# A change to a kernel

A Trainium2 kernel in Tile for eight cores. Each change is traced through the code before it is run; then its result is given, and at the end why.

## The inputs

From the reference program:

~~~python
kernel_name = 'mk_vit_tower_postln_d1_tok_img768_r4_138674'
~~~

The reference program's inputs, by name, type and shape, before any split over the cores:

~~~text
x: bfloat16 [8, 3, 512, 192]
L0_tok_freq_bands: bfloat16 [6]
L0_tok_W: bfloat16 [192, 6912]
L0_attn_w_qkv: bfloat16 [576, 192]
L0_attn_b_qkv: bfloat16 [576]
L0_attn_w_proj: bfloat16 [192, 192]
L0_attn_b_proj: bfloat16 [192]
L0_ffn_gate_w: bfloat16 [8, 192]
L0_ffn_w13: bfloat16 [8, 1024, 192]
L0_ffn_w2: bfloat16 [8, 192, 512]
L0_ffn_norm_w: bfloat16 [8, 192]
~~~

## The kernel

This version passes the check below.

~~~python
import numpy as np
import concourse.bass as bass
from concourse import mybir
from concourse.kernels.custom_comms.mesh import tile_mesh_allgather_device
dt = mybir.dt
A = mybir.AluOpType
AF = mybir.ActivationFunctionType
AX = mybir.AxisListType
ET = mybir.EngineType
BF, F16, F32, I32 = dt.bfloat16, dt.float16, dt.float32, dt.int32
R8 = ("core_a", "core_b", "hbm")
ALL = [list(range(8))]
CAP = 1280.0
SLOTS = 64
SINSCALE = 6.2831845 / 65536.0
def input_shard_spec():
    return {
        "x": (R8, None, None, None),
        "L0_tok_W": (R8, None),
        "L0_ffn_w13": (R8, None, None),
        "L0_ffn_w2": (R8, None, None),
        "L0_ffn_norm_w": (R8, None),
    }
def kernel(tc, ins, outs):
    nc = tc.nc
    V, S, G, T, Y = nc.vector, nc.scalar, nc.gpsimd, nc.tensor, nc.sync
    out = outs[0]
    with tc.sbuf_pool(name="cst", bufs=1) as cst, tc.sbuf_pool(name="wk", bufs=2) as wk, \
            tc.psum_pool(name="big", bufs=2) as pbig, tc.psum_pool(name="sm", bufs=4) as psm:
        def C(shape, d, name):
            return cst.tile(shape, d, name=name)
        def W(shape, d, name, bufs=2):
            return wk.tile(shape, d, name=name, bufs=bufs)
        def SM(shape, d):
            return psm.tile(shape, d, name="sm")
        def BIG(shape=(128, 2, 512), d=F32):
            return pbig.tile(list(shape), d, name="big")
        x_s = C([128, 4, 576], BF, "x_s")
        xv = ins["x"][:, :, :, :].flatten().rearrange("(p t c) -> p t c", t=4, p=128)
        fqb = C([128, 6], BF, "fqb")
        w_s = C([96, 1536], BF, "w_s")
        w_r = C([24, 768], BF, "w_r")
        for j in range(4):
            (Y if j % 2 == 0 else S).dma_start(out=w_s[24 * j:24 * j + 24, :], in_=ins["L0_tok_W"][:, 1536 * j:1536 * j + 1536])
        S.dma_start(out=w_r[:], in_=ins["L0_tok_W"][:, 6144:6912])
        Y.dma_start(out=x_s[:, 0:2, :], in_=xv[:, 0:2, :])
        S.dma_start(out=fqb[:], in_=ins["L0_tok_freq_bands"][:].partition_broadcast(128))
        Y.dma_start(out=x_s[:, 2:4, :], in_=xv[:, 2:4, :])
        wq_s = C([96, 6, 192], BF, "wq_s")
        Y.dma_start(out=wq_s[:], in_=ins["L0_attn_w_qkv"][:, :].rearrange("(j p) c -> p j c", p=96))
        wp_s = C([96, 2, 192], BF, "wp_s")
        Y.dma_start(out=wp_s[:], in_=ins["L0_attn_w_proj"][:, :].rearrange("(j p) c -> p j c", p=96))
        idf = C([128, 128], F32, "idf")
        G.memset(idf[:], 0.0)
        G.affine_select(out=idf[:], in_=idf[:], compare_op=A.not_equal, fill=1.0, base=0, pattern=[[-1, 128]], channel_multiplier=1)
        idb = C([128, 128], BF, "idb")
        G.tensor_copy(idb[:], idf[:])
        off = C([128, 1], F32, "off")
        G.memset(off[0:64, :], 0.0)
        G.memset(off[64:128, :], 16384.0)
        qwa = C([128, 36, 32], BF, "qwa")
        qwb = C([65, 36, 32], BF, "qwb")
        hTa = C([128, 512], F16, "hTa")
        hTb = C([65, 512], F16, "hTb")
        oTa = C([128, 512], F16, "oTa")
        oTb = C([65, 512], F16, "oTb")
        fq = C([128, 6], F32, "fq")
        xT = C([128, 5, 512], BF, "xT")
        wv = w_s[:].rearrange("o (d k) -> o k d", k=12)
        wr = w_r[:].rearrange("o (d k) -> o k d", k=12)
        qkT = C([128, 2, 3, 512], F16, "qkT")
        Vt = C([128, 4, 12, 17], F16, "Vt")
        h32 = C([128, 4, 192], F32, "h32")
        wpa = C([128, 192], BF, "wpa")
        wpb = C([65, 192], BF, "wpb")
        PCS = [[0], [1, 2], [3, 4, 5]]
        mine = [C([128, 216 * len(p)], BF, f"wmine{k}") for k, p in enumerate(PCS)]
        ev = [C([128, 8, 216 * len(p)], BF, f"WT{k}") for k, p in enumerate(PCS)]
        WT = [e[:].rearrange("p r (j o) -> p r j o", o=24) for e in ev]
        WI = {i: (k, q) for k, p in enumerate(PCS) for q, i in enumerate(p)}
        dum = C([1, 1], F32, "dum")
        G.memset(dum[:], 0.0)
        deferred = []
        def x_transposes(hf):
            hs = slice(256 * hf, 256 * hf + 256)
            pa = BIG([128, 4, 256], BF)
            pb = SM([128, 256], BF)
            for tt in range(2):
                t = 2 * hf + tt
                c = slice(128 * tt, 128 * tt + 128)
                for d in range(4):
                    T.transpose(pa[:, d, c], x_s[:, t, 128 * d:128 * d + 128], idb[:])
                for s in range(2):
                    T.transpose(pb[64 * s:64 * s + 64, c], x_s[:, t, 512:576], idb[:])
            if hf == 0:
                S.copy(xT[:, 0:2, hs], pa[:, 0:2, :])
                V.tensor_copy(xT[:, 2:4, hs], pa[:, 2:4, :])
                V.tensor_copy(xT[:, 4, hs], pb[:])
            else:
                deferred.append(lambda: (V.tensor_copy(xT[:, 0:4, hs], pa[:]), V.tensor_copy(xT[:, 4, hs], pb[:])))
        def w_piece(pc):
            ps = SM([128, 9 * len(PCS[pc]), 24], BF)
            for q, i in enumerate(PCS[pc]):
                for s in range(2):
                    T.transpose(ps[:, 9 * q + 4 * s:9 * q + 4 * s + 4, :].rearrange("p j o -> p (j o)"), wv[:, 6 * s + i, :], idb[0:96, 0:96])
            for q, i in enumerate(PCS[pc]):
                for s in range(2):
                    T.transpose(ps[64 * s:64 * s + 64, 9 * q + 8, :], wr[:, 6 * s + i, :], idb[0:24, 0:24])
            if pc == 2:
                return lambda: V.tensor_copy(mine[pc][:], ps[:].rearrange("p j o -> p (j o)"))
            S.copy(mine[pc][:], ps[:].rearrange("p j o -> p (j o)"))
        def phase(hf, i, pool):
            hs = slice(256 * hf, 256 * hf + 256)
            ph = W([128, 9, 256], I32, "ph", 3)
            V.tensor_scalar(ph[:, 0:4, :], xT[:, 0:4, hs], fq[:, i:i + 1], None, A.mult)
            if not pool:
                V.tensor_scalar(ph[:, 4:8, :], xT[:, 0:4, hs], fq[:, i:i + 1], 16384.0, A.mult, A.add)
                V.tensor_scalar(ph[:, 8, :], xT[:, 4, hs], fq[:, i:i + 1], off[:, 0:1], A.mult, A.add)
            else:
                V.tensor_scalar(ph[:, 4:6, :], xT[:, 0:2, hs], fq[:, i:i + 1], 16384.0, A.mult, A.add)
                G.tensor_scalar(ph[:, 6:8, :], xT[:, 2:4, hs], fq[:, i:i + 1], 16384.0, A.mult, A.add)
                G.tensor_scalar(ph[:, 8, :], xT[:, 4, hs], fq[:, i:i + 1], off[:, 0:1], A.mult, A.add)
            return ph
        sins = []
        def sin(c, ph):
            ft = W([128, 9, 256], F16, "ft", 4)
            lo = ph[:].rearrange("p a b -> p (a b)").bitcast(dt.int16).rearrange("p (a b t) -> p a b t", t=2, b=256)[:, :, :, 0]
            if c == 0:
                parts = [(slice(0, 4), slice(0, 256)), (slice(4, 9), slice(0, 256))]
            elif c == 11:
                parts = [(slice(0, 9), slice(0, 128)), (slice(0, 9), slice(128, 256))]
            else:
                parts = [(slice(0, 9), slice(0, 256))]
            for a, b in parts:
                sins.append(S.activation(ft[:, a, b], lo[:, a, b], AF.Sin, scale=SINSCALE).ins)
            return ft
        def tok_mm(acc, i, ft):
            for tt in range(2):
                for j in range(9):
                    T.matmul(acc[:, tt, :], lhsT=ft[:, j, 128 * tt:128 * tt + 128], rhs=WT[WI[i][0]][:, :, 9 * WI[i][1] + j, :],
                             start=(i == 0 and j == 0 and tt == 0), stop=(i == 5 and j == 8), skip_group_check=True)
        def h_evac(hf, acc):
            h16 = W([128, 2, 192], F16, "h16")
            if hf == 0:
                V.tensor_copy(h16[:], acc[:])
            else:
                for tt in range(2):
                    V.tensor_copy(h16[:, tt, :], acc[:, tt, :])
            return h16
        def h_tr(hf, h16):
            hs = slice(256 * hf, 256 * hf + 256)
            ph = SM([128, 2, 256], F16)
            for tt in range(2):
                T.transpose(ph[:, 0, 128 * tt:128 * tt + 128], h16[:, tt, 0:128], idh[:])
                T.transpose(ph[0:64, 1, 128 * tt:128 * tt + 128], h16[:, tt, 128:192], idh[:])
            return lambda: (V.tensor_copy(hTa[:, hs], ph[:, 0, :]), V.tensor_copy(hTb[0:64, hs], ph[0:64, 1, :]))
        def qkv_qk(hf):
            hs = slice(256 * hf, 256 * hf + 256)
            for qd in range(3):
                ps = SM([128, 2, 256], F32)
                for w in range(2):
                    hsl = slice(12 * w + 4 * qd, 12 * w + 4 * qd + 4)
                    T.matmul(ps[:, w, :], lhsT=qwa[:, hsl, :].rearrange("p a b -> p (a b)"), rhs=hTa[:, hs], start=True, stop=False)
                    T.matmul(ps[:, w, :], lhsT=qwb[:, hsl, :].rearrange("p a b -> p (a b)"), rhs=hTb[:, hs], start=False, stop=True)
                V.tensor_copy(qkT[:, :, qd, hs], ps[:])
        def qkv_v(hf, acc):
            for tt in range(2):
                t = 2 * hf + tt
                ts = slice(128 * t, 128 * t + 128)
                ps = SM([128, 12, 17], F32)
                T.matmul(ps[:], lhsT=hTa[:, ts], rhs=qwa[:, 24:36, 0:17], start=True, stop=False)
                T.matmul(ps[:], lhsT=hTb[:, ts], rhs=qwb[:, 24:36, 0:17], start=False, stop=True)
                V.tensor_copy(Vt[:, t, :, :], ps[:])
            V.tensor_copy(h32[:, 2 * hf:2 * hf + 2, :], acc[:])
        def prep_attn():
            pa = SM([128, 36, 16], BF)
            pb = SM([64, 36, 16], BF)
            for j in range(6):
                T.transpose(pa[:, 6 * j:6 * j + 6, :].rearrange("p a b -> p (a b)"), wq_s[:, j, 0:128], idb[0:96, 0:96])
                T.transpose(pb[:, 6 * j:6 * j + 6, :].rearrange("p a b -> p (a b)"), wq_s[:, j, 128:192], idb[0:96, 0:96])
            return lambda: (V.tensor_copy(qwa[:, :, 0:16], pa[:]), V.tensor_copy(qwb[0:64, :, 0:16], pb[:]))
        def prep_proj():
            pa = SM([128, 192], BF)
            pb = SM([64, 192], BF)
            for j in range(2):
                T.transpose(pa[:, 96 * j:96 * j + 96], wp_s[:, j, 0:128], idb[0:96, 0:96])
                T.transpose(pb[:, 96 * j:96 * j + 96], wp_s[:, j, 128:192], idb[0:96, 0:96])
            return lambda: (V.tensor_copy(wpa[:], pa[:]), V.tensor_copy(wpb[0:64, :], pb[:]))
        exps = []
        groups = [(a, kp, hp) for a in range(2) for kp in range(2) for hp in range(6)]
        Sq, Pq, O = [], [], []
        def attn_s(a, kp, hp):
            qs = slice(256 * a, 256 * a + 256)
            Sx = BIG([128, 2, 2, 256])
            for kk in range(2):
                kt = 2 * kp + kk
                for j in range(2):
                    h = 2 * hp + j
                    p0 = 32 * (h % 4)
                    T.matmul(Sx[:, j, kk, :], lhsT=qkT[p0:p0 + 32, 1, h // 4, 128 * kt:128 * kt + 128],
                             rhs=qkT[p0:p0 + 32, 0, h // 4, qs], start=True, stop=True, tile_position=(p0, 0))
            return Sx
        def attn_e(Sx):
            P = W([128, 2, 2, 256], BF, "P", 4)
            with tc.issue_after(sins[-1]):
                exps.append(S.activation(P[:].rearrange("p a b c -> p (a b c)"), Sx[:].rearrange("p a b c -> p (a b c)"), AF.Exp, scale=0.25).ins)
            return P
        def attn_pv(a, kp, hp, P, O):
            for kk in range(2):
                kt = 2 * kp + kk
                for j in range(2):
                    h = 2 * hp + j
                    for qt in range(2):
                        T.matmul(O[:, qt, h, :], lhsT=P[:, j, kk, 128 * qt:128 * qt + 128], rhs=Vt[:, kt, h, 0:17],
                                 start=(kp == 0 and kk == 0 and h == 0 and qt == 0), stop=(kp == 1 and kk == 1), skip_group_check=True)
        chunks = [(0, 0), (0, 1), (1, 0), (1, 1)] + [(hf, i) for hf in range(2) for i in range(2, 6)]
        idh = C([128, 128], F16, "idh")
        G.tensor_copy(idh[:], idf[:])
        G.memset(hTb[64:65, :], 1.0)
        G.memset(oTb[64:65, :], 1.0)
        G.memset(qwa[:], 0.0)
        G.memset(qwb[:], 0.0)
        G.memset(qwb[64:65, 12:36, 16:17], 1.0)
        with tc.manual_schedule(engines={ET.PE, ET.DVE, ET.Activation, ET.Pool}):
            S.activation(dum[:], dum[:], AF.Sin)
            wrm = C([128, 512], BF, "wrm")
            V.memset(wrm[:], 0.0)
            pw0 = BIG()
            for k in range(7):
                T.matmul(pw0[:, k % 2, :], lhsT=wrm[:, 0:128], rhs=wrm[:], start=True, stop=True)
            V.tensor_scalar(fq[:], fqb[:], 65536.0, None, A.mult)
            w_piece(0)
            x_transposes(0)
            w_piece(1)
            wp2 = w_piece(2)
            phs = {0: phase(0, 0, False)}
            x_transposes(1)
            fts = {0: sin(0, phs[0])}
            phs[1] = phase(*chunks[1], False)
            wp2()
            deferred.pop()()
            accs = [SM([128, 2, 192], F32), SM([128, 2, 192], F32)]
            dl_ = {}
            def tok_step(c):
                hf, i = chunks[c]
                if c + 1 < 12:
                    fts[c + 1] = sin(c + 1, phs[c + 1])
                if c + 2 < 12:
                    phs[c + 2] = phase(*chunks[c + 2], c + 2 >= 5)
                if c == 4:
                    dl_["pw"]()
                if c == 8:
                    dl_["h16"] = h_evac(0, accs[0])
                if c == 9:
                    dl_["hq"]()
                tok_mm(accs[hf], i, fts[c])
                if c == 3:
                    dl_["pw"] = prep_attn()
                if c == 8:
                    dl_["hq"] = h_tr(0, dl_["h16"])
                if c == 9:
                    qkv_qk(0)
                if c == 10:
                    qkv_v(0, accs[0])
                    O.append(SM([128, 2, 12, 17], F32))
                    for g in range(2):
                        Sq.append(attn_s(*groups[g]))
                if c == 11:
                    for g in range(2):
                        Pq.append(attn_e(Sq[g]))
            with tc.collective(replica_groups=ALL, shared_outs=[e[:] for e in ev], sems=3) as cc:
                def send(k):
                    return cc.remote_dma_broadcast_einops(ev[k][:], mine[k][:], remote_sem=cc.sems[k], repeat="R p f -> S p R f")
                def recv(k, inc):
                    cc.wait_inc(cc.sems[k], inc, acquire=[ev[k][:]])
                i0 = send(0)
                i1 = send(1)
                recv(0, i0)
                recv(1, i1)
                i2 = send(2)
                recv(2, i2)
            Y.dma_start(out=qwb[64:65, :, 0:16], in_=ins["L0_attn_b_qkv"][:].rearrange("(a h d) -> a h d", a=1, d=16))
            Y.dma_start(out=wpb[64:65, :], in_=ins["L0_attn_b_proj"][:].unsqueeze(0))
            for c in range(12):
                tok_step(c)
            for g in range(2, 6):
                if g == 2:
                    h16 = h_evac(1, accs[1])
                Sq.append(attn_s(*groups[g]))
                if g == 2:
                    hq = h_tr(1, h16)
                    hq()
                if g == 3:
                    qkv_qk(1)
                if g == 4:
                    qkv_v(1, accs[1])
                Pq.append(attn_e(Sq[g]))
                attn_pv(*groups[g - 2], Pq[g - 2], O[0])
        g_s = C([8, 192], BF, "g_s")
        Y.dma_start(out=g_s[:], in_=ins["L0_ffn_gate_w"][:, :])
        w13_s = C([128, 8, 192], BF, "w13_s")
        ld = Y.dma_start(out=w13_s[:], in_=ins["L0_ffn_w13"][:, :, :].flatten().rearrange("(m p c) -> p m c", m=8, p=128))
        tc.add_manual_dep(ld.ins, sins[6].name, mybir.DependencyInfo(mybir.DependencyClass.Sync, mybir.DependencyReason.DATA), reason="after the W exchange")
        w2_s = C([96, 2, 512], BF, "w2_s")
        Y.dma_start(out=w2_s[:], in_=ins["L0_ffn_w2"][:, :, :].flatten().rearrange("(j p h) -> p j h", p=96, h=512))
        nwa = C([128, 1], BF, "nwa")
        nwb = C([128, 1], BF, "nwb")
        nwv = ins["L0_ffn_norm_w"][:, :].flatten().unsqueeze(1)
        Y.dma_start(out=nwa[:], in_=nwv[0:128, :])
        for k in range(2):
            Y.dma_start(out=nwb[64 * k:64 * k + 64, :], in_=nwv[128:192, :])
        pid = Y.partition_id()
        tab = np.zeros((8, 8, 8), np.float32)
        for r in range(8):
            tab[r, :r, :] = 1.0
        ltab = nc.inline_tensor(tab.reshape(8, 64))
        ltm = C([128, 8, 8], F32, "ltm")
        Y.dma_start(out=ltm[:].rearrange("p r e -> p (r e)"), in_=ltab[bass.ds(pid, 1), :].partition_broadcast(128).rearrange("p a f -> p (a f)"))
        ones = C([128, 128], BF, "ones")
        G.memset(ones[:], 1.0)
        ut = C([128, 128], BF, "ut")
        G.memset(ut[:], 1.0)
        G.affine_select(out=ut[:], in_=ut[:], compare_op=A.is_gt, fill=0.0, base=0, pattern=[[1, 128]], channel_multiplier=-1)
        uti = C([128, 128], BF, "uti")
        G.memset(uti[:], 1.0)
        G.affine_select(out=uti[:], in_=uti[:], compare_op=A.is_ge, fill=0.0, base=0, pattern=[[1, 128]], channel_multiplier=-1)
        iota = C([128, SLOTS], BF, "iota")
        G.iota(iota[:], pattern=[[1, SLOTS]], base=1, channel_multiplier=0, allow_small_or_imprecise_dtypes=True)
        gTa = C([128, 8], F32, "gTa")
        gTb = C([64, 8], F32, "gTb")
        EW = C([128, 8, 2304], F16, "EW")
        def prep_ffn():
            pa = SM([128, 8], BF)
            pb = SM([64, 8], BF)
            T.transpose(pa[:], g_s[:, 0:128], idb[0:8, 0:8])
            T.transpose(pb[:], g_s[:, 128:192], idb[0:8, 0:8])
            V.tensor_copy(gTa[:], pa[:])
            V.tensor_copy(gTb[:], pb[:])
            me = C([128, 2304], F16, "emine")
            ps = SM([128, 8, 128], BF)
            for m in range(8):
                T.transpose(ps[:, m, :], w13_s[:, m, 0:128], idb[:])
            V.tensor_scalar(me[:, 0:1024], ps[:].rearrange("p a b -> p (a b)"), nwa[:, 0:1], None, A.mult)
            ps = SM([128, 4, 128], BF)
            for m in range(8):
                p0 = 64 * (m // 4)
                T.transpose(ps[p0:p0 + 64, m % 4, :], w13_s[:, m, 128:192], idb[:])
            V.tensor_scalar(me[:, 1024:1536], ps[:].rearrange("p a b -> p (a b)"), nwb[:, 0:1], None, A.mult)
            ps = SM([128, 4, 192], BF)
            for k in range(4):
                for j in range(2):
                    T.transpose(ps[:, k, 96 * j:96 * j + 96], w2_s[:, j, 128 * k:128 * k + 128], idb[0:96, 0:96])
            V.tensor_copy(me[:, 1536:2304], ps[:].rearrange("p a b -> p (a b)"))
            tile_mesh_allgather_device(tc, EW[:], me[:], "R p f -> S p R f", replica_groups=ALL)
        def rsqrt(v, n, name):
            ti = W([128, n], I32, name + "_i")
            y = W([128, n], F32, name + "_y")
            q = W([128, n], F32, name + "_q")
            V.tensor_scalar(ti[:], v.bitcast(I32), 1, None, A.logical_shift_right)
            V.tensor_scalar(y[:].bitcast(I32), ti[:], -1.0, 1597463007.0, A.mult, A.add)
            for _ in range(2):
                V.scalar_tensor_tensor(q[:], y[:], -0.5, y[:], A.mult, A.mult)
                V.tensor_tensor(q[:], q[:], v, A.mult)
                V.scalar_tensor_tensor(y[:], q[:], 1.5, y[:], A.add, A.mult)
            return y
        x1 = C([128, 4, 192], F32, "x1")
        lg = C([128, 4, 8], F32, "lg")
        wgt = C([128, 4, 8], F32, "wgt")
        msk = C([128, 4, 10], BF, "msk")
        G.memset(msk[:], 0.0)
        z = C([128, 4, 256], F16, "z")
        Pm = W([128, 2, 8, 2 * SLOTS], F16, "ft", 4)
        zg = W([128, 2, 2, 8, 2 * SLOTS], F16, "ph", 3)
        def post_half(a, O):
            qs = slice(256 * a, 256 * a + 256)
            tl = slice(2 * a, 2 * a + 2)
            o16 = W([128, 2, 12, 16], F16, "o16")
            rec = W([128, 2, 12], F32, "rec")
            zs = W([128, 2, 12], F32, "zsum")
            V.tensor_copy(zs[:], O[:, :, :, 16])
            V.reciprocal(rec[:], zs[:])
            V.tensor_tensor(o16[:], O[:, :, :, 0:16], rec[:].unsqueeze(3).to_broadcast([128, 2, 12, 16]), A.mult)
            po = SM([128, 2, 256], F16)
            for qt in range(2):
                ov = o16[:, qt].rearrange("p h d -> p (h d)")
                T.transpose(po[:, 0, 128 * qt:128 * qt + 128], ov[:, 0:128], idh[:])
                T.transpose(po[0:64, 1, 128 * qt:128 * qt + 128], ov[:, 128:192], idh[:])
            V.tensor_copy(oTa[:, qs], po[:, 0, :])
            V.tensor_copy(oTb[0:64, qs], po[0:64, 1, :])
            yv = W([128, 2, 192], F32, "yv")
            st = W([128, 2, 6], F32, "st")
            mv = W([128, 2, 2], F32, "mv")
            ps = SM([128, 2, 192], F32)
            for qt in range(2):
                ts = slice(256 * a + 128 * qt, 256 * a + 128 * qt + 128)
                T.matmul(ps[:, qt, :], lhsT=oTa[:, ts], rhs=wpa[:], start=(qt == 0), stop=False, skip_group_check=True)
                T.matmul(ps[:, qt, :], lhsT=oTb[:, ts], rhs=wpb[:], start=False, stop=True, skip_group_check=True)
            V.tensor_tensor(yv[:], ps[:], h32[:, tl, :], A.add)
            for qt in range(2):
                V.bn_stats(st[:, qt, :], yv[:, qt, :])
            for qt in range(2):
                V.bn_aggr(mv[:, qt, :], st[:, qt, :])
            ve = W([128, 2, 2], F32, "ve")
            V.tensor_scalar(ve[:, 0, :], mv[:, :, 1], 1e-5, None, A.add)
            V.tensor_scalar(ve[:, 1, :], mv[:, :, 1], 1.0 + 0.25e-6, 0.25e-11, A.mult, A.add)
            rs = rsqrt(ve[:].rearrange("p a b -> p (a b)"), 4, "r1")
            for qt in range(2):
                t = 2 * a + qt
                V.tensor_scalar(x1[:, t, :], yv[:, qt, :], mv[:, qt, 0:1], rs[:, qt:qt + 1], A.subtract, A.mult)
            for qt in range(2):
                t = 2 * a + qt
                G.tensor_scalar(z[:, t, 0:192], yv[:, qt, :], mv[:, qt, 0:1], rs[:, 2 + qt:3 + qt], A.subtract, A.mult)
                G.tensor_copy(z[:, t, 192:256], z[:, t, 128:192])
            pl = SM([128, 2, 8], F32)
            px = SM([128, 2, 2, 128], F32)
            for qt in range(2):
                t = 2 * a + qt
                T.transpose(px[:, qt, 0, :], x1[:, t, 0:128], idf[:])
                T.transpose(px[0:64, qt, 1, :], x1[:, t, 128:192], idf[:])
            xa = W([128, 2, 128], F32, "xa")
            xb = W([64, 2, 128], F32, "xb")
            V.tensor_copy(xa[:], px[:, :, 0, :])
            V.tensor_copy(xb[:], px[0:64, :, 1, :])
            for qt in range(2):
                T.matmul(pl[:, qt, :], lhsT=xa[:, qt, :], rhs=gTa[:], start=(qt == 0), stop=False, skip_group_check=True)
                T.matmul(pl[:, qt, :], lhsT=xb[:, qt, :], rhs=gTb[:], start=False, stop=True, skip_group_check=True)
            V.tensor_copy(lg[:, tl, :], pl[:])
            m8 = W([128, 2, 8], F32, "m8")
            for qt in range(2):
                V.max(out=m8[:, qt, :], in_=lg[:, 2 * a + qt, :])
            V.tensor_tensor(msk[:, tl, 0:8], lg[:, tl, :], m8[:, :, 1:2].to_broadcast([128, 2, 8]), A.is_ge)
            pq = SM([128, 2, 8], F32)
            T.matmul(pq[:], lhsT=uti[:], rhs=msk[:, tl, 0:8], start=True, stop=True)
            sl = W([128, 2, 8], BF, "sl")
            V.tensor_tensor(sl[:], pq[:], msk[:, tl, 0:8], A.mult)
            for qt in range(2):
                V.tensor_tensor(Pm[:, a, :, SLOTS * qt:SLOTS * qt + SLOTS], iota[:].unsqueeze(1).to_broadcast([128, 8, SLOTS]), sl[:, qt, :].unsqueeze(2).to_broadcast([128, 8, SLOTS]), A.is_equal)
            for qt in range(2):
                t = 2 * a + qt
                for k in range(2):
                    pg = SM([128, 8, SLOTS], F32)
                    T.matmul(pg[:], lhsT=z[:, t, 128 * k:128 * k + 128], rhs=Pm[:, a, :, SLOTS * qt:SLOTS * qt + SLOTS], start=True, stop=True)
                    V.tensor_copy(zg[:, a, k, :, SLOTS * qt:SLOTS * qt + SLOTS], pg[:])
            mid = W([128, 2], F32, "mid")
            V.tensor_tensor(mid[:], m8[:, :, 0], m8[:, :, 1], A.add)
            dl = W([128, 2, 8], F32, "dl")
            V.scalar_tensor_tensor(dl[:], lg[:, tl, :], 2.0, mid[:].unsqueeze(2).to_broadcast([128, 2, 8]), A.mult, A.subtract)
            S.activation(dl[:], dl[:], AF.Tanh, scale=0.5)
            V.scalar_tensor_tensor(wgt[:, tl, :], dl[:], 1.0, msk[:, tl, 0:8], A.add, A.mult)
            bz = W([128, 4], F32, "bz")
            zf = zs[:].rearrange("p a h -> p (a h)")
            V.tensor_reduce(bz[:, 0:1], zf, AX.X, A.max)
            V.tensor_reduce(bz[:, 1:2], zf, AX.X, A.min)
            V.tensor_reduce(bz[:, 2:3], sl[:].rearrange("p a e -> p (a e)"), AX.X, A.max)
            V.tensor_scalar(bz[:, 0:1], bz[:, 0:1], 1e30, None, A.is_lt)
            V.tensor_scalar(bz[:, 1:2], bz[:, 1:2], 1e-30, None, A.is_gt)
            V.tensor_scalar(bz[:, 2:3], bz[:, 2:3], float(SLOTS) + 0.5, None, A.is_lt)
            V.tensor_tensor(bz[:, 0:1], bz[:, 0:1], bz[:, 1:2], A.mult)
            V.tensor_tensor(msk[:, 2 * a, 8:9], bz[:, 0:1], bz[:, 2:3], A.mult)
        cw = C([128, 4, 8], F32, "cw")
        sc1 = C([128, 4], F32, "sc1")
        allc = C([128, 8, 10], F32, "allc")
        Pw = W([128, 2, 8, 2 * SLOTS], F16, "ft", 4)
        def route():
            pc = SM([128, 10], F32)
            for t in range(4):
                T.matmul(pc[:], lhsT=ones[:], rhs=msk[:, t, :], start=(t == 0), stop=(t == 3))
            cnt = C([128, 10], F32, "cnt")
            V.tensor_copy(cnt[:], pc[:])
            tile_mesh_allgather_device(tc, allc[:], cnt[:], "R p f -> S p R f", replica_groups=ALL)
            pp = SM([128, 8], F32)
            for t in range(4):
                T.matmul(pp[:], lhsT=ut[:], rhs=msk[:, t, 0:8], start=(t == 0), stop=(t == 3))
            pos = C([128, 4, 8], F32, "pos")
            V.tensor_copy(pos[:, 0, :], pp[:])
            for t in range(3):
                V.tensor_tensor(pos[:, t + 1, :], pos[:, t, :], msk[:, t, 0:8], A.add)
            bs = C([128, 8, 8], F32, "bs")
            V.tensor_tensor(bs[:], allc[:, :, 0:8], ltm[:], A.mult)
            base = C([128, 8], F32, "base")
            V.tensor_reduce(base[:], bs[:].rearrange("p r e -> p e r"), AX.X, A.add)
            V.tensor_scalar(base[:], base[:], -1.0, CAP, A.mult, A.add)
            V.tensor_tensor(pos[:], pos[:], base[:].unsqueeze(1).to_broadcast([128, 4, 8]), A.is_lt)
            V.scalar_tensor_tensor(cw[:], pos[:], 0.5, wgt[:], A.mult, A.mult)
            V.tensor_reduce(sc1[:], cw[:], AX.X, A.add)
            V.tensor_scalar(sc1[:], sc1[:], 1.0, None, A.add)
            cwb = C([128, 4, 8], F16, "cwb")
            V.tensor_copy(cwb[:], cw[:])
            for t in range(4):
                c = slice(SLOTS * (t % 2), SLOTS * (t % 2) + SLOTS)
                V.tensor_tensor(Pw[:, t // 2, :, c], Pm[:, t // 2, :, c], cwb[:, t, :].unsqueeze(2).to_broadcast([128, 8, SLOTS]), A.mult)
        ys = W([128, 2, 8, 192], F16, "wsag", 1)
        def moe(a, after):
            for e in range(8):
                wa = EW[:, e, 0:1024].rearrange("p (m h) -> p m h", h=128)
                wb = EW[:, e, 1024:1536].rearrange("p (m h) -> p m h", h=128)
                w2 = EW[:, e, 1536:2304].rearrange("p (k d) -> p k d", d=192)
                gu = BIG([128, 2, 4, 128])
                for j in range(4):
                    for w in range(2):
                        T.matmul(gu[:, w, j, :], lhsT=wa[:, 4 * w + j, :], rhs=zg[:, a, 0, e, :], start=(j == 0), stop=False, skip_group_check=True)
                for j in range(4):
                    for w in range(2):
                        T.matmul(gu[:, w, j, :], lhsT=wb[64 * w:64 * w + 64, j, :], rhs=zg[64 * w:64 * w + 64, a, 1, e, :], start=False, stop=True, skip_group_check=True)
                sg = W([128, 4, 128], F16, "sg", 3)
                with tc.issue_after(after):
                    S.activation(sg[:], gu[:, 0], AF.Silu)
                hid = W([128, 4, 128], F16, "hid", 3)
                V.tensor_tensor(hid[:], gu[:, 1], sg[:], A.mult)
                py = SM([128, 192], F32)
                for k in range(4):
                    T.matmul(py[:], lhsT=hid[:, k, :], rhs=w2[:, k, :], start=(k == 0), stop=(k == 3))
                S.copy(ys[:, a, e, :], py[:])
        yo = C([128, 4, 192], F32, "yo")
        def final(a):
            tl = slice(2 * a, 2 * a + 2)
            pt = SM([128, 8, 128], F16)
            for e in range(8):
                T.transpose(pt[:, e, :], Pw[:, a, e, :], idh[:])
            PT = W([128, 8, 128], F16, "PT")
            V.tensor_copy(PT[:], pt[:])
            acc = BIG()
            for e in range(8):
                for tt in range(2):
                    T.matmul(acc[:, tt, 0:192], lhsT=PT[64 * tt:64 * tt + 64, e, :], rhs=ys[64 * tt:64 * tt + 64, a, e, :],
                             start=(e == 0), stop=(e == 7), skip_group_check=True)
            st = W([128, 2, 6], F32, "fst")
            mv = W([128, 2, 2], F32, "fmv")
            for tt in range(2):
                t = 2 * a + tt
                V.scalar_tensor_tensor(yo[:, t, :], x1[:, t, :], sc1[:, t:t + 1], acc[:, tt, 0:192], A.mult, A.add)
                V.bn_stats(st[:, tt, :], yo[:, t, :])
            for tt in range(2):
                V.bn_aggr(mv[:, tt, :], st[:, tt, :])
            ve = W([128, 2], F32, "fve")
            V.tensor_scalar(ve[:], mv[:, :, 1], 1e-5, None, A.add)
            rs = rsqrt(ve[:], 2, "rf")
            ob = W([128, 384], BF, "ob")
            for tt in range(2):
                t = 2 * a + tt
                V.tensor_scalar(ob[:, 192 * tt:192 * tt + 192], yo[:, t, :], mv[:, tt, 0:1], rs[:, tt:tt + 1], A.subtract, A.mult)
            ag = W([128, 8, 384], BF, "ph", 3)
            tile_mesh_allgather_device(tc, ag[:], ob[:], "R p f -> S p R f", replica_groups=ALL)
            ov = out[:, :, :].rearrange("r (p t) c -> p r (t c)", t=4)
            Y.dma_start(out=ov[:, :, 384 * a:384 * a + 384], in_=ag[:])
        O.append(SM([128, 2, 12, 17], F32))
        for g in range(6, 24):
            Sq.append(attn_s(*groups[g]))
            attn_pv(*groups[g - 2], Pq[g - 2], O[groups[g - 2][0]])
            Pq.append(attn_e(Sq[g]))
            if g == 6:
                prep_ffn()
            if g == 7:
                prep_proj()()
        for g in (22, 23):
            attn_pv(*groups[g], Pq[g], O[1])
        post_half(0, O[0])
        post_half(1, O[1])
        route()
        moe(0, exps[-1])
        final(0)
        moe(1, exps[-1])
        final(1)
~~~

## The check

Each version is built for the chip and then run in the instruction-level simulator with its race detector on. The run must end, and the outputs must be finite and agree with the reference within bounds. A version can fail by a data race, a semaphore race, a deadlock, NaN or inf, wrong values, a read of memory that it has not written, or a refusal by the build. The simulator fills memory that was never written with NaN and refuses most reads of bytes that still belong to an earlier tile. Tile gives a tile its slot at its first write; tiles of one tag take their slots in the order in which the code first writes them, while other ready work may be reordered; a deadlock over slots is found when the kernel is built.

## Change 1, to the kernel above

~~~diff
--- before.py
+++ after.py
@@ -69,7 +69,7 @@
         wv = w_s[:].rearrange("o (d k) -> o k d", k=12)
         wr = w_r[:].rearrange("o (d k) -> o k d", k=12)
         qkT = C([128, 2, 3, 512], F16, "qkT")
-        Vt = C([128, 4, 12, 17], F16, "Vt")
+        Vt = C([128, 4, 12, 32], F16, "Vt")
         h32 = C([128, 4, 192], F32, "h32")
         wpa = C([128, 192], BF, "wpa")
         wpb = C([65, 192], BF, "wpb")
@@ -170,7 +170,7 @@
                 ps = SM([128, 12, 17], F32)
                 T.matmul(ps[:], lhsT=hTa[:, ts], rhs=qwa[:, 24:36, 0:17], start=True, stop=False)
                 T.matmul(ps[:], lhsT=hTb[:, ts], rhs=qwb[:, 24:36, 0:17], start=False, stop=True)
-                V.tensor_copy(Vt[:, t, :, :], ps[:])
+                V.tensor_copy(Vt[:, t, :, 0:17], ps[:])
             V.tensor_copy(h32[:, 2 * hf:2 * hf + 2, :], acc[:])
         def prep_attn():
             pa = SM([128, 36, 16], BF)
@@ -201,24 +201,28 @@
                              rhs=qkT[p0:p0 + 32, 0, h // 4, qs], start=True, stop=True, tile_position=(p0, 0))
             return Sx
         def attn_e(Sx):
-            P = W([128, 2, 2, 256], BF, "P", 4)
+            P = W([128, 2, 2, 256], BF, "P", 6)
             with tc.issue_after(sins[-1]):
                 exps.append(S.activation(P[:].rearrange("p a b c -> p (a b c)"), Sx[:].rearrange("p a b c -> p (a b c)"), AF.Exp, scale=0.25).ins)
             return P
-        def attn_pv(a, kp, hp, P, O):
+        def new_o():
+            return SM([128, 2, 256], F32), SM([128, 256], F32)
+        def attn_pv(g):
+            a, kp, hp = groups[g]
+            qd = hp // 2
             for kk in range(2):
                 kt = 2 * kp + kk
-                for j in range(2):
-                    h = 2 * hp + j
-                    for qt in range(2):
-                        T.matmul(O[:, qt, h, :], lhsT=P[:, j, kk, 128 * qt:128 * qt + 128], rhs=Vt[:, kt, h, 0:17],
-                                 start=(kp == 0 and kk == 0 and h == 0 and qt == 0), stop=(kp == 1 and kk == 1), skip_group_check=True)
-        chunks = [(0, 0), (0, 1), (1, 0), (1, 1)] + [(hf, i) for hf in range(2) for i in range(2, 6)]
+                for j in range(4):
+                    o = O[a][0][32 * j:32 * j + 32, qd, :] if qd < 2 else O[a][1][32 * j:32 * j + 32, :]
+                    T.matmul(o, lhsT=Vt[:, kt, 4 * qd + j, :], rhs=Pq[g + j // 2][:, j % 2, kk, :],
+                             start=(kp == 0 and kk == 0 and qd != 1), stop=(kp == 1 and kk == 1), skip_group_check=True, tile_position=(0, 32 * j))
+        chunks = [(hf, i) for hf in range(2) for i in range(6)]
         idh = C([128, 128], F16, "idh")
         G.tensor_copy(idh[:], idf[:])
         G.memset(hTb[64:65, :], 1.0)
         G.memset(oTb[64:65, :], 1.0)
         G.memset(qwa[:], 0.0)
+        G.memset(Vt[:], 0.0)
         G.memset(qwb[:], 0.0)
         G.memset(qwb[64:65, 12:36, 16:17], 1.0)
         with tc.manual_schedule(engines={ET.PE, ET.DVE, ET.Activation, ET.Pool}):
@@ -247,22 +251,21 @@
                     fts[c + 1] = sin(c + 1, phs[c + 1])
                 if c + 2 < 12:
                     phs[c + 2] = phase(*chunks[c + 2], c + 2 >= 5)
-                if c == 4:
+                if c == 2:
                     dl_["pw"]()
+                if c == 7:
+                    dl_["h16"] = h_evac(0, accs[0])
                 if c == 8:
-                    dl_["h16"] = h_evac(0, accs[0])
-                if c == 9:
                     dl_["hq"]()
                 tok_mm(accs[hf], i, fts[c])
-                if c == 3:
+                if c == 0:
                     dl_["pw"] = prep_attn()
+                if c == 7:
+                    dl_["hq"] = h_tr(0, dl_["h16"])
                 if c == 8:
-                    dl_["hq"] = h_tr(0, dl_["h16"])
+                    qkv_qk(0)
                 if c == 9:
-                    qkv_qk(0)
-                if c == 10:
                     qkv_v(0, accs[0])
-                    O.append(SM([128, 2, 12, 17], F32))
                     for g in range(2):
                         Sq.append(attn_s(*groups[g]))
                 if c == 11:
@@ -283,6 +286,7 @@
             Y.dma_start(out=wpb[64:65, :], in_=ins["L0_attn_b_proj"][:].unsqueeze(0))
             for c in range(12):
                 tok_step(c)
+            O.append(new_o())
             for g in range(2, 6):
                 if g == 2:
                     h16 = h_evac(1, accs[1])
@@ -295,7 +299,8 @@
                 if g == 4:
                     qkv_v(1, accs[1])
                 Pq.append(attn_e(Sq[g]))
-                attn_pv(*groups[g - 2], Pq[g - 2], O[0])
+                if g % 2 == 1:
+                    attn_pv(g - 3)
         g_s = C([8, 192], BF, "g_s")
         Y.dma_start(out=g_s[:], in_=ins["L0_ffn_gate_w"][:, :])
         w13_s = C([128, 8, 192], BF, "w13_s")
@@ -336,7 +341,7 @@
             T.transpose(pb[:], g_s[:, 128:192], idb[0:8, 0:8])
             V.tensor_copy(gTa[:], pa[:])
             V.tensor_copy(gTb[:], pb[:])
-            me = C([128, 2304], F16, "emine")
+            me = W([128, 2304], F16, "ft", 4)
             ps = SM([128, 8, 128], BF)
             for m in range(8):
                 T.transpose(ps[:, m, :], w13_s[:, m, 0:128], idb[:])
@@ -377,9 +382,16 @@
             o16 = W([128, 2, 12, 16], F16, "o16")
             rec = W([128, 2, 12], F32, "rec")
             zs = W([128, 2, 12], F32, "zsum")
-            V.tensor_copy(zs[:], O[:, :, :, 16])
+            oU = W([128, 3, 256], F16, "oU")
+            V.tensor_copy(oU[:, 0:2, :], O[0][:])
+            V.tensor_copy(oU[:, 2, :], O[1][:])
+            pt = SM([128, 2, 12, 32], F16)
+            for qt in range(2):
+                for qd in range(3):
+                    T.transpose(pt[:, qt, 4 * qd:4 * qd + 4, :].rearrange("p h d -> p (h d)"), oU[:, qd, 128 * qt:128 * qt + 128], idh[:])
+            V.tensor_copy(zs[:], pt[:, :, :, 16])
             V.reciprocal(rec[:], zs[:])
-            V.tensor_tensor(o16[:], O[:, :, :, 0:16], rec[:].unsqueeze(3).to_broadcast([128, 2, 12, 16]), A.mult)
+            V.tensor_tensor(o16[:], pt[:, :, :, 0:16], rec[:].unsqueeze(3).to_broadcast([128, 2, 12, 16]), A.mult)
             po = SM([128, 2, 256], F16)
             for qt in range(2):
                 ov = o16[:, qt].rearrange("p h d -> p (h d)")
@@ -448,15 +460,16 @@
             S.activation(dl[:], dl[:], AF.Tanh, scale=0.5)
             V.scalar_tensor_tensor(wgt[:, tl, :], dl[:], 1.0, msk[:, tl, 0:8], A.add, A.mult)
             bz = W([128, 4], F32, "bz")
-            zf = zs[:].rearrange("p a h -> p (a h)")
-            V.tensor_reduce(bz[:, 0:1], zf, AX.X, A.max)
-            V.tensor_reduce(bz[:, 1:2], zf, AX.X, A.min)
-            V.tensor_reduce(bz[:, 2:3], sl[:].rearrange("p a e -> p (a e)"), AX.X, A.max)
-            V.tensor_scalar(bz[:, 0:1], bz[:, 0:1], 1e30, None, A.is_lt)
-            V.tensor_scalar(bz[:, 1:2], bz[:, 1:2], 1e-30, None, A.is_gt)
-            V.tensor_scalar(bz[:, 2:3], bz[:, 2:3], float(SLOTS) + 0.5, None, A.is_lt)
-            V.tensor_tensor(bz[:, 0:1], bz[:, 0:1], bz[:, 1:2], A.mult)
-            V.tensor_tensor(msk[:, 2 * a, 8:9], bz[:, 0:1], bz[:, 2:3], A.mult)
+            V.tensor_reduce(bz[:, 0:1], oU[:].rearrange("p a b -> p (a b)"), AX.X, A.max)
+            V.tensor_reduce(bz[:, 1:2], oU[:].rearrange("p a b -> p (a b)"), AX.X, A.min)
+            V.tensor_reduce(bz[:, 2:3], zs[:].rearrange("p a h -> p (a h)"), AX.X, A.min)
+            V.tensor_reduce(bz[:, 3:4], sl[:].rearrange("p a e -> p (a e)"), AX.X, A.max)
+            V.tensor_scalar(bz[:, 0:1], bz[:, 0:1], 6e4, None, A.is_lt)
+            V.tensor_scalar(bz[:, 1:2], bz[:, 1:2], -6e4, None, A.is_gt)
+            V.tensor_scalar(bz[:, 2:3], bz[:, 2:3], 0.0625, None, A.is_gt)
+            V.tensor_scalar(bz[:, 3:4], bz[:, 3:4], float(SLOTS) + 0.5, None, A.is_lt)
+            V.tensor_tensor(bz[:, 0:2], bz[:, 0:2], bz[:, 2:4], A.mult)
+            V.tensor_tensor(msk[:, 2 * a, 8:9], bz[:, 0:1], bz[:, 1:2], A.mult)
         cw = C([128, 4, 8], F32, "cw")
         sc1 = C([128, 4], F32, "sc1")
         allc = C([128, 8, 10], F32, "allc")
@@ -543,17 +556,18 @@
             tile_mesh_allgather_device(tc, ag[:], ob[:], "R p f -> S p R f", replica_groups=ALL)
             ov = out[:, :, :].rearrange("r (p t) c -> p r (t c)", t=4)
             Y.dma_start(out=ov[:, :, 384 * a:384 * a + 384], in_=ag[:])
-        O.append(SM([128, 2, 12, 17], F32))
         for g in range(6, 24):
             Sq.append(attn_s(*groups[g]))
-            attn_pv(*groups[g - 2], Pq[g - 2], O[groups[g - 2][0]])
+            if g == 14:
+                O.append(new_o())
+            if g % 2 == 0:
+                attn_pv(g - 2)
             Pq.append(attn_e(Sq[g]))
             if g == 6:
                 prep_ffn()
             if g == 7:
                 prep_proj()()
-        for g in (22, 23):
-            attn_pv(*groups[g], Pq[g], O[1])
+        attn_pv(22)
         post_half(0, O[0])
         post_half(1, O[1])
         route()
~~~

### Trace

1. Hunks in order.
 - `Vt` grows to [128,4,12,32] F16 and its copy writes columns 0:17.
 - Tag "P" goes from 4 to 6 slots.
 - `new_o` allocates two "sm" tiles: [128,2,256] F32 (2048 B) and [128,256] F32.
 - `attn_pv(g)` now emits O transposed, with `Vt` stationary and a column tile per head.
 - `chunks` becomes half-major, and `G.memset(Vt[:], 0.0)` is added.
 - The `tok_step` indices for prep, evac, qkv and S move; the O allocation moves behind the loop.
 - PV runs on every second g.
 - `me` moves to tag "ft".
 - `post_half` copies O to `oU`, transposes into `pt`, and reads `zs` and `o16` from there.
 - The `bz` guard is rebuilt.
 - The second O is allocated at g == 14, with a tail `attn_pv(22)`.

2. `Vt`: the memset covers all 32 columns before the manual block, and `V.tensor_copy(Vt[:, t, :, 0:17], ps[:])` follows on DVE. Pool to DVE is a tracked WAW. Columns 17:32 stay 0, so the stationary [128,32] is fully written.

3. PV operands. lhsT `Vt[:, kt, 4*qd+j, :]` is [K=128, M=32]; rhs `Pq[...][:, j%2, kk, :]` is [128,256] BF. F16 against BF was already mixed before (lhsT P BF, rhs Vt F16). The output is partitions 32j..32j+31, 256 columns, with tile position (0,32j), matching the output's start partition. For qd = hp//2 with hp even, g=0 gives heads 0..3 from Pq[0] (heads 0,1) and Pq[1] (heads 2,3): j//2 picks the tile and j%2 the head. Correct.

4. Accumulation flags. Tile 0 holds qd 0 and 1 in one bank; qd 0 has start at kp=0, kk=0 on each quadrant j, clearing that bank × quadrant. qd 1 never starts: its first matmul finds clear bits and overwrites, provided qd 0's start came earlier. Order is g=0 (qd 0), g=2 (qd 1), g=4 (qd 2, own bank, start). At g=0 kk=1 start is False and accumulates. Quadrants are separate, so j's start leaves other quadrants alone. Different column tiles share a bank legally and the row tile is always 0. This closes through the zero-region rule in the Trainium skill's PSUM page.

5. Pairing of trips. The first loop, g=2..5: g=3 calls `attn_pv(0)` after Pq[3] is appended, reading Pq[0], Pq[1]; g=5 calls attn_pv(2). Then g=6 calls attn_pv(4), reading Pq[4], Pq[5], both present; g=22 calls attn_pv(20); the tail is attn_pv(22). All even g from 0 to 22 are covered. For a=1, g starts at 12 and attn_pv(12) runs at g=14, where `O.append(new_o())` comes just before. `O[a]` exists.

6. P slots: 6. At g=3 live are Pq 0..3. At g=5, Pq[5] is written before attn_pv(2): live 2..5. At g=8, Pq[6] and Pq[7]; attn_pv(6) precedes Pq[8]. At most 4 live, so no cycle.

7. "big" slots: two, each 4096 B, 2 banks. Sq[0] and Sq[1] are allocated at c=9, and their exps come at c=11 after the sins. At g=2, Sq[2] waits for exp of Sq[0], issued at c=11. `attn_e` uses `issue_after(sins[-1])`; sins are all emitted by c=10, whose branch emits sin(11). Same ACT queue, in order.

8. "sm" slots: four, one bank each. Before the loop: pieces 0,1,2 and two `pb` tiles, then `accs` two. accs[0] is first written at c=0. Slots come at first write. At c=0, `dl_["pw"] = prep_attn()` takes pa and pb: with accs[0] that is 3 live. accs[1] is first written at c=6. prep's evacuation is at c=2. pa is 36*16*2=1152 B, fitting a bank. Does the order of first writes now conflict with the order of tile() calls? accs[1] was allocated before pa yet is written later; slots follow first write, so this is harmless. Under the old order the same pattern held with c=2 against c=3.

9. Remaining "sm" use. c=6: accs[1] written; live 2. c=7: h_evac(0) reads accs[0] after c=5 completes i=5; h_tr's ph takes a third. c=8: `hq` evacuates ph, then tok_mm, then qkv_qk(0) with three ps tiles through the two free slots, each evacuated by DVE behind its matmuls. c=9: qkv_v(0) with two ps, then h32 copy frees accs[0]. After c=9 only accs[1] is live. attn_s(0), attn_s(1) use queries 0:256 and keys kt 0,1, i.e. tokens 0:256, from qkv_qk(0). Good.

10. O tiles written first at g=3 (attn_pv(0): tile 0 only) and g=5 or 6 (tile 1 by attn_pv(4) at g=6). Between: g=2 h_evac(1), `hq` ph one slot; g=3 qkv_qk(1) three ps, with accs[1] live: accs[1], ps, ps, ps. Each ps is evacuated on DVE directly, so slots return. Then O tile 0 takes one: live accs[1], O0. g=4: qkv_v(1) two ps and the accs[1] copy. g=4's and g=5's S for kp=0 read keys 0:256 only. Then only O0 is live.

11. At g=6: attn_pv(4) writes O1 tile, live 2. prep_ffn: pa, pb evacuated, then ps tiles one by one with two free slots. g=7 prep_proj takes two, then evacuates. g=14: attn_pv(12) writes a second O tile 0, g=18's attn_pv(16) writes its tile 1: now 4 of 4 are live until post_half(0). Does anything after g=18 need "sm" before O[0] is freed? attn_s uses BIG, so no. post_half(0) first emits the DVE copies of O[0][0] and O[0][1] into `oU`, freeing two slots, and only then writes `pt`. Closed by `V.tensor_copy(oU[:, 2, :], O[1][:])`.

12. post_half(0) with O[1] holding two slots: two remain. pt (2*12*32*2=1536 B), freed after o16; po; ps; then pl and px: px first written by transposes, pl later after px is copied. pq, pg singles. Two suffice even with pl plus px. A deadlock over slots does not arise.

13. "ft" now carries `me` (4608 B, equal to 9*256*2=4608) between the 12 sins and Pm, Pw. First-write order: ft 0..11, me at g=6, Pm in post_half, Pw in route. `Pm = W(...)` and `Pw` are 4096 B each. me is read by the remote broadcast of the allgather; its release rests on tracked waits within the helper, whose body is omitted. Four slots: me, Pm, Pw plus one spare, so even an unreleased me does not block: slots rotate over ft 8..11, all freed by c=11. Pm need not reuse me's slot. No local hazard; the remote writes go to EW, not to ft.

14. Chunk reorder and W arrival: c=2 now needs WT piece 2 (i=3..5) at c=3 rather than c=7, and i=2 in piece 1 at c=2. The waits are `recv(2, i2)` with `acquire=[ev[k][:]]`, so data readers wait. Emitted before the loop, on which queue is not printed. xT second half comes from `deferred.pop()()`, before phase of c=6. Phase at c=0 prefetches chunk 2: (0,2), xT half 0. "ph" has 3 slots, ft 4: unchanged distances. The manual dep `sins[6]`: sins are c=0 two parts, so index 6 is sin for c=5, emitted at c=4, whose ft slot waits tok_mm at c=1, needing piece 1 only. Is "after the W exchange" still implied? ft for c=5 reuses slot c=1; piece 2's arrival is not implied by it. `ld` is a plain load into `w13_s`, touching no exchange bytes, so this is only timing.

15. Does prep_attn at c=0 have wq_s? It is a tracked load. At c=2 its evacuation writes qwa 0:16 after the Pool memset; the bias DMA to `qwb[64:65]` is ordered by tracking.

16. oU: O values unnormalised in F16: sums of exp over 512 keys, range guarded by 6e4. oU row 32j+16 is the sum; rows 17:31 are 0. Are all 128 partitions × 3 × 256 written? qd 0,1,2, j 0..3: yes. The transpose F16 in, F16 out, 128×128 with idh, gives pt[token, h, d] with partition 32j+d to column (4qd+j)*32+d. Correct. `pt[:, :, :, 16]` is a strided PSUM read, legal for VectorE.

17. bz: columns 0..3 written; bz[:,0:2]*bz[:,2:4] then bz0*bz1. msk column 8 gets the flag; no printed consumer reads `allc[:, :, 8]`, so it cannot change output. In-place operands have identical extents. `oU` min/max are finite.

18. SBUF: Vt +4*12*15*2=1440 B, P +2*2048=4096 B, oU 2*1536=3072 B, emine −4608 B: net about +4000 B. Large existing tiles: EW 36864, ev 8*216*6*2=20736, ph 3*9216, ft 4*4608, zg inside ph 8192. With roughly 208 KiB usable, the total is taken to fit; `wsag` 6144 and ag 6144 are small.

19. Forecast weighing: the riskiest accesses are qd 1 without start, closed by qd 0's earlier start in the same bank × quadrants on the in-order PE, and the four "sm" slots full at g=18, closed by the `oU` copies. F16 rounding of O (about 5e-4 relative) could tip a near-tie in the top-2 routing, a small residual risk. No fault was found; a pass is expected.

Verdict before the run: it passes the check (chance of passing: 80 in 100).

### Result

The version passed the check.

## Why change 1 passed

A near version read memory that it had not written, or went out of bounds:

~~~text
concourse.bass_interp.WorkerFailure: Worker process crashed during simulation: 1 (exit code 1), 2 (exit code 1), 3 (exit code 1), 4 (exit code 1), 5 (exit code 1), 6 (exit code 1), 7 (exit code 1), 8 (exit code 1)
Worker 1 raised RuntimeError: Attempt to read data for psum tensor sm_613 (id: 21) accessed memory that's potentially conflicting with
- sm_637 (line 35, id: 26)
(The other workers' errors are in this exception's `raised`, and on stderr.)
~~~

From that version to this one:

~~~diff
--- before.py
+++ after.py
@@ -70,5 +70,5 @@
         wr = w_r[:].rearrange("o (d k) -> o k d", k=12)
         qkT = C([128, 2, 3, 512], F16, "qkT")
-        Vt = C([128, 4, 12, 17], F16, "Vt")
+        Vt = C([128, 4, 12, 32], F16, "Vt")
         h32 = C([128, 4, 192], F32, "h32")
         wpa = C([128, 192], BF, "wpa")
@@ -171,5 +171,5 @@
                 T.matmul(ps[:], lhsT=hTa[:, ts], rhs=qwa[:, 24:36, 0:17], start=True, stop=False)
                 T.matmul(ps[:], lhsT=hTb[:, ts], rhs=qwb[:, 24:36, 0:17], start=False, stop=True)
-                V.tensor_copy(Vt[:, t, :, :], ps[:])
+                V.tensor_copy(Vt[:, t, :, 0:17], ps[:])
             V.tensor_copy(h32[:, 2 * hf:2 * hf + 2, :], acc[:])
         def prep_attn():
@@ -214,5 +214,5 @@
                 kt = 2 * kp + kk
                 for j in range(4):
-                    o = O[a][0][32 * j:32 * j + 17, qd, :] if qd < 2 else O[a][1][32 * j:32 * j + 17, :]
+                    o = O[a][0][32 * j:32 * j + 32, qd, :] if qd < 2 else O[a][1][32 * j:32 * j + 32, :]
                     T.matmul(o, lhsT=Vt[:, kt, 4 * qd + j, :], rhs=Pq[g + j // 2][:, j % 2, kk, :],
                              start=(kp == 0 and kk == 0 and qd != 1), stop=(kp == 1 and kk == 1), skip_group_check=True, tile_position=(0, 32 * j))
@@ -223,4 +223,5 @@
         G.memset(oTb[64:65, :], 1.0)
         G.memset(qwa[:], 0.0)
+        G.memset(Vt[:], 0.0)
         G.memset(qwb[:], 0.0)
         G.memset(qwb[64:65, 12:36, 16:17], 1.0)
@@ -341,5 +342,5 @@
             V.tensor_copy(gTa[:], pa[:])
             V.tensor_copy(gTb[:], pb[:])
-            me = C([128, 2304], F16, "emine")
+            me = W([128, 2304], F16, "ft", 4)
             ps = SM([128, 8, 128], BF)
             for m in range(8):
~~~

The place most likely to break is the transposed PV output. `post_half` copies the whole tile with `V.tensor_copy(oU[:, 0:2, :], O[0][:])`, all 128 partitions, and transposes `oU` with a full 128-wide identity, so every row of every 32-partition head block must have been written, here by a matmul.

In the passing version each matmul writes `32 * j:32 * j + 32`, its stationary operand `Vt[:, kt, 4 * qd + j, :]` is 32 columns wide, and `G.memset(Vt[:], 0.0)` defines columns 17:32. The four heads fill 128 partitions.

The near version had `32 * j:32 * j + 17` and a 17-wide `Vt`. Rows 17 to 31 of each block were never written by the O tile, so the full-height copy reached PSUM bytes last belonging to an earlier tile of the rotating "sm" tag. The message fits: a read of `sm_613` met memory "potentially conflicting with" `sm_637`. It names neither instruction nor tile role, but both names carry the "sm" tag, and the `Vt` and row-range hunks are the only differences that bear on PSUM, so `sm_613` is read as an O tile. The rule, that most reads of bytes that still belong to another tile are refused, comes from the check and the message. The hunk moving `me` to "ft" concerns SBUF and cannot cause a PSUM message.

On a chip. No chip run of this version is shown, and a pass in the simulator leaves that open.

The trace in hindsight. Step 16 decided it: "qd 0,1,2, j 0..3: yes", with step 2 for the `Vt` memset. False steps: 8, "Under the old order the same pattern held with c=2 against c=3": the old `chunks` first wrote accs[1] at c=2, before the tiles of `prep_attn` at c=3, so there the first writes followed the order of the tile() calls. Step 14, "c=2 now needs WT piece 2 (i=3..5) at c=3", contradicts itself: piece 2 is first needed at c=3; "rather than c=7" is also false, since the old `chunks` put i=3 at c=5. Step 18's total was guessed, not summed. Step 13 rests on the unprinted allgather helper. Step 14's open point about the queue of the waits does not arise: `cc.wait_inc` as used here executes nothing and holds no engine, and this core's later accesses to `ev[k]` wait for the count. The pass settles the slot and space doubts, and the F16 rounding doubt for the simulator only.

To carry over. When matmuls write head blocks at 32-partition offsets and a later copy reads the full tile height, check that each block writes all 32 rows and that the padding columns of the stationary operand are initialised.
